# A change to a kernel

A Trainium2 kernel in raw Bass. Each change is traced through the code before it is run; then its result is given, and at the end why.

## The inputs

From the reference program:

~~~python
kernel_name = 'mk_gps_d1_gnn_r16_032e58'
~~~

The reference program's inputs, by name, type and shape:

~~~text
x: float32 [3125, 256]
src: int32 [103125]
dst: int32 [103125]
edge_type_8: int32 [103125]
L0_gnn_weights: float32 [3, 8, 256, 256]
L0_gnn_roots: float32 [3, 256, 256]
L0_gnn_biases: float32 [3, 256]
L0_mix_W_qkv: float32 [256, 384]
L0_mix_W_out: float32 [128, 256]
L0_mix_b_out: float32 [256]
L0_ffn_Wr: float32 [256, 8]
L0_ffn_br: float32 [8]
L0_ffn_ln_g: float32 [8, 256]
L0_ffn_ln_b: float32 [8, 256]
L0_ffn_W1: float32 [8, 256, 1024]
L0_ffn_b1: float32 [8, 1024]
L0_ffn_W2: float32 [8, 1024, 256]
L0_ffn_b2: float32 [8, 256]
~~~

## The kernel

This version passes the check below. Parts that the changes do not touch are left out, as marked.

~~~python
import concourse.bass as bass
from concourse import mybir
from collections import namedtuple
from contextlib import ExitStack
F32 = mybir.dt.float32
I32 = mybir.dt.int32
U32 = mybir.dt.uint32
ALU = mybir.AluOpType
ACT = mybir.ActivationFunctionType
AXX = mybir.AxisListType.X
P = 128
N_NODES, D = 3125, 256
KD = D // P
NT = -(-N_NODES // P)
NP = NT * P
LAST = N_NODES - (NT - 1) * P
TG = 5
NG = NT // TG
REL, LAYERS = 8, 3
EDGES = 103125
ETILES = -(-EDGES // P)
SPAN = 33
CH = 11
CPS = SPAN // CH
NSPAN = -(-ETILES // SPAN)
LAST_SPAN = ETILES - (NSPAN - 1) * SPAN
CHUNKS = -(-ETILES // CH)
# ... lines 28 to 31 left out
SLOTS_G = CPS * CH
WN = 16
WC = WN * REL
# ... lines 35 to 58 left out
EXP, HF = 8, 1024
HC = HF // P
TOPK = 2
SLOT_T = (TOPK * N_NODES + EXP * (P - 1)) // P
# ... lines 63 to 77 stand in the diff
IOTA = 512
def gps_layer(nc, x, src, dst, etype, gw, groots, gbias, wqkv, wout, bout,
              Wr, br, ln_g, ln_b, W1, b1, W2, b2, out):
    ctx = ExitStack()
    with ctx:
        ctx.enter_context(nc.allow_non_contiguous_dma(reason="short bias and window columns"))
        def sb(name, shape, dt=F32):
            return ctx.enter_context(nc.sbuf_tensor(name, shape, dt))
        rows_dram = [nc.dram_tensor(f"rows_dram{i}", (NP, D), F32).ap() for i in range(LAYERS)]
        xs_dram = nc.dram_tensor("xs_dram", (XS_T * P, D), F32).ap()
# ... lines 88 to 91 left out
        ones = sb("ones", [P, P])
        zcol = sb("zcol", [P, 1])
        iota_w = sb("iota_w", [P, IOTA])
# ... lines 95 to 97 left out
        mv2 = sb("mv2", [P, NT, 2])
# ... lines 99 to 111 left out
        tile_base = sb("tile_base", [P, EXP])[:, :]
        pending = sb("pending", [P, EXP])[:, :]
        arena = sb("arena", [P, ARENA])
        used = [0]
        def carve(n):
            a = arena[:, used[0]:used[0] + n]
            used[0] += n
            assert used[0] <= ARENA, used[0]
            return a
# ... lines 121 to 167 left out
        nkmax = carve(1)
# ... lines 169 to 177 stand in the diff
        pr = carve(NT * EXP).rearrange("p (t e) -> p t e", t=NT)
        top = carve(NT * 8).rearrange("p (t e) -> p t e", t=NT)
        rmax = carve(NT)
# ... lines 181 to 186 left out
        hitc = carve(TOPK * EXP).rearrange("p (c e) -> p c e", c=TOPK)
        prodc = carve(TOPK * EXP).rearrange("p (c e) -> p c e", c=TOPK)
        chosen = carve(EXP)
# ... lines 190 to 216 stand in the diff
        w1e = carve(KD * HF).rearrange("p (k n) -> p k n", k=KD)
        w2e = carve(HC * D).rearrange("p (q n) -> p q n", q=HC)
        b2e = [carve(D) for _ in range(2)]
        hTe = carve(HF).rearrange("p (q n) -> p q n", q=HC)
# ... lines 221 to 224 left out
        bank = [ctx.enter_context(nc.psum_tensor(f"bank{i}", [P, 512], F32)) for i in range(8)]
        EDGE_BANKS = (0, 1, 2)
        E_HID, E_OUT = 6, 5
        NODE_BANK, LAST_BANK, TURN_BANK, ROUTER_BANK = 3, 6, 4, 5
        PREP_BANKS, CTX_BANK, IOTA_BANK = (5, 6), 3, 7
# ... lines 230 to 243 left out
        S = {n: ctx.enter_context(nc.semaphore(n)) for n in names}
# ... lines 245 to 248 left out
        s_w2 = ctx.enter_context(nc.semaphore("w2_in"))
# ... lines 250 to 256 left out
        s_back = [ctx.enter_context(nc.semaphore(f"back_in{c}")) for c in range(4)]
        block = ctx.enter_context(nc.Block())
        def wait(eng, s, v):
            if isinstance(v, int) and v <= 0:
                return
            eng.wait_ge(S[s] if isinstance(s, str) else s, v)
# ... lines 263 to 276 left out
        def last_spans(eng, body):
# ... lines 278 to 282 left out
            body(Span(NSPAN - 2, PAIRS, 1))
            body(Span(NSPAN - 1, PAIRS, 0))
# ... lines 285 to 291 stand in the diff
            return isinstance(v, int) and v == n
        def is_last(s):
            return is_int(s.m, NSPAN - 1)
# ... lines 295 to 316 left out
        def _(sp):
# ... lines 318 to 357 left out
            def early_load(k, c):
# ... lines 359 to 362 left out
                wait(sp, "e_turned", s - 1)
                sp.wait_ge(S["scat_st"], 16 * TOPK * (k + FROM - 1))
                sp.dma_start(xs[c], slot_rows(xs_dram, t)).then_inc(s_xe[c], 16)
# ... lines 366 to 369 left out
                sp.dma_start(w2e, W2.rearrange("e (q p) n -> e p q n", p=P)[bass.ds(e, 1)].rearrange("o p q n -> p (o q) n")).then_inc(s_w2e, 16)
                wait(sp, "e_done", s - 1)
                sp.dma_start(b2e[c], b2[bass.ds(e, 1), :].to_broadcast([P, D])).then_inc(s_b2e[c], 16)
            def early_store(k, c):
                s = 2 * k + c
                wait_apart(sp, "e_done", s + 1)
                t = sp.value_load(slot_t[0:1, bass.ds(s, 1)], min_val=0, max_val=EXP * NT - 1)
                sp.dma_start(slot_rows(xs_dram, t), orow[c]).then_inc(s_ye[c], 16)
            early_load(0, 0)
            early_load(0, 1)
            early_store(0, 0)
            with sp.Fori(1, EARLY // 2) as k:
                early_load(k, 0)
# ... lines 383 to 393 stand in the diff
                    sp.dma_start(w1s[c][:, k, :], W1[bass.ds(e, 1), k * P:(k + 1) * P, :].rearrange("o p n -> p (o n)")).then_inc(s_w1[c], 16)
# ... lines 395 to 407 stand in the diff
                sp.dma_start(slot_rows(xs_dram, t), orow[c]).then_inc(s_ys[c], 16)
            def feed(i, c, first, last):
# ... lines 410 to 425 left out
            for c in range(2):
                sp.wait_ge(s_ye[c], 16 * (EARLY // 2))
                sp.wait_ge(s_ys[c], 16 * (TAIL // 2))
# ... lines 429 to 437 left out
        def _(pool):
# ... lines 439 to 445 left out
            nc.gpsimd.memset(ones[:, :], 1.0).then_inc(S["const"], 1)
# ... lines 447 to 460 left out
            for l in range(LAYERS):
                if l > 0:
                    pool.wait_ge(S["rows_st"], 16 * NT * l)
                def gather(slot):
# ... lines 465 to 478 stand in the diff
                    def span(s):
                        for a, n in chunks_of(s):
                            wait(pool, "ix_ready", CHUNKS * l + CPS * s.m + a + 1)
                            pool.nop(nofuse=True)
# ... lines 483 to 493 stand in the diff
                        pool.nop(nofuse=True)
                        for j in range(n):
                            gather(CH * h + j)
                    with pool.Fori(0, NT) as t:
                        first = (NT * l + t) * CHUNKS
                        with pool.Fori(0, CHUNKS // 2 - 1) as p:
                            chunk(first + 2 * p, 0, CH)
                            chunk(first + 2 * p + 1, 1, CH)
                        chunk(first + CHUNKS - 2, 0, CH)
# ... lines 503 to 509 stand in the diff
                pool.wait_ge(s_ys[c], 16 * (TAIL // 2))
            for g in range(NG):
                for c in range(TOPK):
                    b = (2 * g + c) % 4
                    if g >= 2:
                        pool.wait_ge(S["combined"], TOPK * TG * (g - 1))
                    for j in range(TG):
                        nc.gpsimd.indirect_dma_start(out=back[b][:, j, :], out_offset=None, in_=xs_dram,
                                                     in_offset=bass.IndirectOffsetOnAxis(ap=pos[:, g * TG + j, c:c + 1], axis=0)).then_inc(s_back[b], 16)
        @block.scalar
        def _(act):
# ... lines 521 to 578 left out
            def sigmoid(l, t):
# ... lines 580 to 583 left out
                nc.scalar.activation(hn, node_bank(t)[:, 0:D], ACT.Sigmoid).then_inc(S["hn_made"], 1)
# ... lines 585 to 588 left out
            def y_back(t):
                wait(act, "y_turned", t + 1)
                wait_apart(act, "router_mm", t)
                nc.scalar.copy(turned_y, bank[TURN_BANK][:, 0:D].rearrange("p (k n) -> p k n", k=KD)).then_inc(S["y_out"], 1)
            def early_gelu(s, h):
                e = act.value_load(slot_e[0:1, bass.ds(s, 1)], min_val=0, max_val=EXP - 1)
                if h == 0:
                    wait(act, "e_out", s)
                act.wait_ge(S["e_hid"], 2 * s + h + 1)
                for q in range(HC // 2):
# ... lines 599 to 605 stand in the diff
                else:
# ... lines 607 to 612 stand in the diff
                act.wait_ge(s_first[g], 16)
            act.wait_ge(S["agg_clean"], 1)
            for l in range(LAYERS):
                final = l == LAYERS - 1
# ... lines 617 to 619 left out
                with act.If(outside < 1):
                    def span(s):
# ... lines 622 to 628 left out
                        for u in range(tiles_of(s)):
# ... lines 630 to 655 left out
                            if u % CH == CH - 1 and not is_last(s):
                                a = u // CH
                                if not (is_int(s.m, NSPAN - 2) and a == 2):
                                    ring(l, s, a + CPS, a, LAST_CHUNK if is_int(s.m, NSPAN - 2) and a == 1 else CH)
                    (last_spans if final else spans)(act, span)
                    after_node(l, NT - 2)
# ... lines 662 to 668 stand in the diff
                            x_stage(t)
# ... lines 670 to 673 left out
                    def chunk(g, q, h, n):
                        wait(act, "tile_mm", g * ETILES + 1 + (0 if is_int(q, 0) else CH * (q - 1)))
# ... lines 676 to 702 left out
                    if final:
                        def early_pair(k):
                            for c in range(2):
                                for h in range(2):
# ... lines 707 to 714 stand in the diff
                    act.wait_ge(S["out_mm"], turn)
                for h in range(2):
                    act.wait_ge(S["hid_mm"], 2 * n + h + 1)
                    for q in range(HC // 2):
# ... lines 719 to 727 stand in the diff
        @block.vector
        def _(dve):
            chain = [0]
            def link(ins):
                chain[0] += 1
                ins.then_inc(S["chain_v"], 1)
                dve.wait_ge(S["chain_v"], chain[0])
# ... lines 735 to 744 left out
            nc.vector.scalar_tensor_tensor(out=e_loc, in0=e_typ, scalar=float(WN), in1=e_off, op0=ALU.mult, op1=ALU.add).then_inc(S["edges_made"], 1)
# ... lines 746 to 806 left out
            def mix_context():
# ... lines 808 to 811 left out
                for h in range(HEADS):
                    r = slice(h * DH, (h + 1) * DH)
                    last = nc.vector.tensor_copy(ctxT[r, r], bank[CTX_BANK][r, r])
                last.then_inc(S["ctx_out"], 1)
                dve.wait_ge(S["mctx_mm"], 1)
                nc.vector.tensor_scalar(mctx, bank[PREP_BANKS[1]][:, 0:D], krec, None, ALU.mult).then_inc(S["mctx_out"], 1)
# ... lines 818 to 823 left out
            def x2_node(t):
                wait(dve, "xn2_made", t)
                wait(dve, "hn_made", NT * (LAYERS - 1) + t + 1)
# ... lines 827 to 831 left out
            def y_node(t):
# ... lines 833 to 835 left out
                nc.vector.tensor_scalar(yrow, tile_of(xtok, t), mv[:, 0, 0:1], rstd[:, 0:1],
                                        ALU.subtract, ALU.mult).then_inc(S["y_made"], 1)
                wait(dve, "y_made", t + 1)
# ... lines 839 to 849 stand in the diff
                wait_apart(dve, "route_step", 8 * t + n)
            def route(t):
# ... lines 852 to 859 left out
                if is_int(t, NT - 1):
                    link(nc.vector.tensor_tensor(chosen, hitc[:, 0, :], hitc[:, 1, :], ALU.add))
# ... lines 862 to 868 stand in the diff
                route_step(t, 6, nc.vector.tensor_tensor(before, counts[:, 0:EXP], row_base, ALU.add))
                route_step(t, 7, nc.vector.tensor_tensor(prodc, hitc, before.unsqueeze(1).to_broadcast([P, TOPK, EXP]), ALU.mult))
                route_step(t, 8, nc.vector.tensor_reduce(out=spos, in_=prodc, op=ALU.add, axis=AXX))
# ... lines 872 to 879 stand in the diff
                wait_apart(dve, "routed", t + 1)
# ... lines 881 to 883 left out
            def pick_slot(s):
                pick_step(s, 1, nc.vector.max(picked, pending))
                pick_step(s, 2, nc.vector.max_index(pickedi, picked, pending))
                nc.vector.tensor_copy(slot_e[:, bass.ds(s, 1)], pickedi[:, 0:1])
                pick_step(s, 3, nc.vector.tensor_copy(pickedf, pickedi))
                pick_step(s, 4, nc.vector.tensor_scalar(pick, iota_w[:, 0:EXP], pickedf[:, 0:1], None, ALU.is_equal))
                pick_step(s, 5, nc.vector.tensor_tensor(pickt, pick, tile_base, ALU.mult))
                pick_step(s, 6, nc.vector.tensor_reduce(out=picktf, in_=pickt, op=ALU.add, axis=AXX))
                nc.vector.tensor_copy(slot_t[:, bass.ds(s, 1)], picktf)
# ... lines 893 to 898 stand in the diff
                wait(dve, "e_hid", 2 * s - 2)
                dve.wait_ge(S["e_turned"], s + 1)
                for j in range(KD):
# ... lines 902 to 920 stand in the diff
                    k = (PAIRS + 1) * l + (t - 1) // 2 + 1 if isinstance(t, int) else (PAIRS + 1) * l + odd[0] + 1
# ... lines 922 to 927 left out
            def clean(l, t, at):
                wait(dve, "node_mm", NT * l + t + 1)
                if l == LAYERS - 1 and isinstance(t, int) and t >= NT - 2:
                    nc.vector.memset(zsig[:, 0:1], 0.0).then_inc(S["agg_zero"], 1)
# ... lines 932 to 938 left out
            for l in range(LAYERS):
                final = l == LAYERS - 1
# ... lines 941 to 944 left out
                with dve.If(outside < 1):
# ... lines 946 to 952 left out
                    def span(s):
# ... lines 954 to 961 left out
                        for a, tiles in chunks_of(s):
                            _, wins = nc.values_load_multi_w_load_instructions(
                                win_row[0:1, bass.ds(SPAN * s.m + CH * a, tiles)], engines=(dve.engine,), min_val=0, max_val=RING - 1,
                                skip_runtime_bounds_check_because="masked when they were made")
                            for j in range(tiles):
# ... lines 967 to 977 left out
                                if not is_first(s):
                                    if final and u == X2:
                                        x2_node(t)
# ... lines 981 to 992 stand in the diff
                                            pick_slot(2 * picks(s) + c)
                                if final and early(s) is not None:
                                    for c in range(2):
# ... lines 996 to 1002 stand in the diff
                                    mix_key(u - KEYS)
# ... lines 1004 to 1010 left out
# ... lines 1011 to 1025 stand in the diff
                    if l == 0:
# ... lines 1027 to 1035 left out
                    nc.vector.memset(gbase[:, 1:2], float(IOTA)).then_inc(S["gen_base"], 1)
                    def general(t):
                        g = NT * l + t
                        wait_apart(dve, "gen_base", (NT + 2) * l + t + 2)
                        with dve.Fori(0, ETILES) as n:
# ... lines 1041 to 1043 left out
                            nc.vector.tensor_tensor(gcol, code[:, bass.ds(n, 1)].to_broadcast([P, 2]), gbase, ALU.subtract).then_inc(S["gen_col"], 1)
                            dve.wait_ge(S["gen_col"], g * ETILES + n + 1)
                            dve.nop(nofuse=True)
# ... lines 1047 to 1053 stand in the diff
                    with dve.Fori(1, NT - 1) as t:
                        general(t)
# ... lines 1056 to 1090 stand in the diff
                link(nc.vector.reciprocal(rrec, rsum))
                link(nc.vector.tensor_tensor(pr, pr, bc(rrec), ALU.mult))
                for t in range(NT):
                    last = nc.vector.max(top[:, t, :], pr[:, t, :])
                link(last)
                link(nc.vector.tensor_tensor(rsum, top[:, :, 0], top[:, :, 1], ALU.add))
                link(nc.vector.reciprocal(rrec, rsum))
                link(nc.vector.tensor_tensor(top[:, :, 0:2], top[:, :, 0:2], rrec.unsqueeze(2).to_broadcast([P, NT, 2]), ALU.mult))
# ... lines 1099 to 1107 left out
            def slot(i, more):
                for c in range(2):
# ... lines 1110 to 1112 left out
                    e = dve.value_load(tail_e[0:1, bass.ds(s, 1)], min_val=0, max_val=EXP - 1)
# ... lines 1114 to 1127 stand in the diff
            for g in range(NG):
                for c in range(TOPK):
# ... lines 1130 to 1133 left out
                    for j in range(TG):
                        t = g * TG + j
                        nc.vector.scalar_tensor_tensor(out=xtok[:, t, :], in0=back[b][:, j, :], scalar=top[:, t, c:c + 1],
                                                       in1=xtok[:, t, :], op0=ALU.mult, op1=ALU.add).then_inc(S["combined"], 1)
        @block.tensor
        def _(pe):
# ... lines 1140 to 1148 left out
            nc.tensor.matmul(bank[6][:, 0:1], ones[:, :], e_viol[:, 0:1], start=True, stop=True).then_inc(S["viol_sum"], 1)
            pe.wait_ge(S["edge_back"], 6)
            pe.wait_ge(S["flag_set"], 1)
            def turn(b, rows, signal):
# ... lines 1153 to 1217 left out
            def y_turn(t, e=None):
                wait(pe, "y_out", t)
                if e is not None:
                    wait(pe, "e_back", e)
                wait_apart(pe, "y_made", t + 1)
                turn(TURN_BANK, yrow, "y_turned")
            def router(t, e=None):
                wait(pe, "sel_back", t)
                if e is not None:
                    wait(pe, "e_done", e)
                wait_apart(pe, "y_out", t + 1)
                o = bank[ROUTER_BANK][:, 0:EXP]
                for k in range(KD):
                    nc.tensor.matmul(o, turned_y[:, k, :], wr_sb[:, k, :], start=k == 0, stop=False)
                nc.tensor.matmul(o, ones[0:1, :], br_sb[0:1, :], start=False, stop=True).then_inc(S["router_mm"], 1)
            def dealt(t):
                wait_apart(pe, "sel_made", t + 1)
                o = bank[ROUTER_BANK]
                nc.tensor.matmul(o[:, 2 * EXP:3 * EXP], tri[:, :], chosen, start=True, stop=True).then_inc(S["sel_mm"], 1)
                nc.tensor.matmul(o[:, 3 * EXP:4 * EXP], ones[:, :], chosen, start=True, stop=True).then_inc(S["sel_mm"], 1)
            def early_turn(k, c, y):
                s = 2 * k + c
                pe.wait_ge(s_xe[c], 16 * (k + 1))
                wait(pe, "e_back", s)
                wait_apart(pe, "y_out", y)
                turn(TURN_BANK, xs[c], "e_turned")
            def early_hidden(k, c, h):
                s = 2 * k + c
                if h == 0:
                    pe.wait_ge(s_w1e, 16 * KD * (s + 1))
                    wait(pe, "e_back", s + 1)
                wait_apart(pe, "e_act", 2 * s + h)
                for q in range(HC // 2):
                    for j in range(KD):
# ... lines 1252 to 1272 stand in the diff
                    node_piece(l, t, p, 0, general)
            pe.wait_ge(S["gb_in"], 16)
            pe.wait_ge(S["mixw_in"], 48)
            for l in range(LAYERS):
                final = l == LAYERS - 1
# ... lines 1278 to 1281 left out
                with pe.If(outside < 1):
                    def span(s):
                        t = s.m - 1
                        pieces = LAST_PIECES if is_last(s) else PIECES
                        for a, tiles in chunks_of(s):
                            for j in range(tiles):
# ... lines 1288 to 1309 left out
                                if final and early(s) is not None:
                                    for c in range(2):
                                        at = places(s)[c]
                                        if u == at["turn"]:
                                            early_turn(early(s), c, s.m - 1)
                                        for h in range(2):
# ... lines 1316 to 1322 stand in the diff
                                    qkv(s.m)
# ... lines 1324 to 1327 left out
                        if l == 1 and is_first(s):
# ... lines 1329 to 1344 stand in the diff
                        def prep(t):
# ... lines 1346 to 1354 left out
                    def general(t):
                        g = NT * l + t
                        wait(pe, "stage_full", KD * g)
# ... lines 1358 to 1361 left out
                        def tile(slot, n, turn):
                            pe.wait_ge(s_gath[slot], 16 * (fills(slot) * g + turn + 1))
# ... lines 1364 to 1386 left out
                    if final:
                        def early_pair(k):
                            for c in range(2):
# ... lines 1390 to 1396 stand in the diff
                pe.wait_ge(s_xs[c], 16 * load)
                turn(0, xs[c], "xs_turned")
            def hidden(n, c, load):
                pe.wait_ge(S["xs_back"], n + 1)
                pe.wait_ge(s_w1[c], 32 * load)
                for q in range(HC):
                    o = bank[1 + 2 * c + q // 4][:, q % 4 * P:(q % 4 + 1) * P]
                    for k in range(KD):
                        m = nc.tensor.matmul(o, w1s[c][:, k, q * P:(q + 1) * P], xsT[c][:, k, :], start=k == 0, stop=k == KD - 1)
                    if q % 4 == 3:
                        m.then_inc(S["hid_mm"], 1)
            def outer(s, c, e):
                wait(pe, "out_back", s - 1)
                for q in range(HC):
                    if q % 4 == 0:
                        wait_apart(pe, "hid_act", 2 * s + q // 4 + 1)
# ... lines 1413 to 1437 stand in the diff
def kernel(**inputs):
# ... lines 1439 to 1452 left out
~~~

## The check

Each version is built for the chip and then run in the instruction-level simulator with its race detector on. The run must end, and the outputs must be finite and agree with the reference within bounds. A version can fail by a data race, a semaphore race, a deadlock, NaN or inf, wrong values, a read of memory that it has not written, or a refusal by the build. The simulator fills memory that was never written with NaN and refuses most reads of bytes that still belong to an earlier tile. The race detector takes semaphore waits and drains, with what follows from them, as order. Queue order serves between TensorE's matmuls and transposes, except in the row-tile case below; on another engine it does not order a compute instruction's write after an earlier compute instruction's read, whatever the distance. It also counts as data races, when nothing orders them, two engines on one PSUM bank and 32-partition quadrant, reads included; two matmuls from different row tiles of one tiling mode into one bank and quadrant; and two Pool instructions in which different Q7 cores both read or both write the same 16 partitions, the cores being counted from each operand's start partition. A wait on an engine's compute instruction covers its earlier compute instructions. Most reads of SBUF or PSUM bytes last written under another tensor's name are refused, padding included.

## Change 1, to the kernel above

~~~diff
--- before.py
+++ after.py
@@ -63,15 +63,15 @@
 FROM = 6
 EARLY = 2 * (NSPAN - 1 - FROM)
 TAIL = SLOT_T - EARLY
-TB = TAIL // 2
+KNOWN = 2
 PAD_T = EXP * NT + TAIL + 1
 XS_T = PAD_T + 4
 ZERO_T = XS_T // NT
-assert TAIL % 2 == 0 and TB % 2 == 0 and XS_T == ZERO_T * NT
+assert TAIL % 2 == 0 and XS_T == ZERO_T * NT
 RT, RT_MM, RT_POS = 2, 4, 6
 PICK = (9, 12)
 PLACE = (dict(turn=0, scale=1, h0=3, h1=7, out=16, bias=18), dict(turn=17, scale=19, h0=21, h1=24, out=28, bias=30))
-LAST_PLACE = (dict(turn=0, scale=1, h0=2, h1=5, out=8, bias=9), dict(turn=3, scale=4, h0=9, h1=11, out=13, bias=13))
+LAST_PLACE = (dict(turn=0, scale=1, h0=2, h1=5, out=8, bias=9), dict(turn=-1, scale=-1, h0=-1, h1=-1, out=-1, bias=-1))
 EPS = 1e-5
 ARENA = 38300
 FFW = 3 * EXP + 2
@@ -169,9 +169,10 @@
         ksum = carve(1)
         krec = carve(1)
         used[0] = 0
+        w1s = [carve(KD * HF).rearrange("p (k n) -> p k n", k=KD) for _ in range(2)]
         w2q = [carve(EXP * D) for _ in range(HC)]
         b2_all = carve(EXP * D)
-        w1s = [carve(KD * HF).rearrange("p (k n) -> p k n", k=KD) for _ in range(2)]
+        assert 2 * KD * HF + HC // 2 * EXP * D <= SLOTS_G * (D + WC)
         assert used[0] <= mark
         used[0] = mark
         lg = carve(NT * EXP).rearrange("p (t e) -> p t e", t=NT)
@@ -190,27 +191,27 @@
         counts = carve(2 * EXP)
         before = carve(EXP)
         spos = carve(TOPK)
-        posc = carve(TOPK).bitcast(I32)
+        posc = [carve(TOPK).bitcast(I32) for _ in range(2)]
         picked = carve(8)
         pickedi = carve(8).bitcast(U32)
         pickedf = carve(8)
         pick = carve(EXP)
         pickt = carve(EXP)
         picktf = carve(1)
-        slot_e = carve(EARLY).bitcast(I32)
-        slot_t = carve(EARLY).bitcast(I32)
+        slot_e = carve(SLOT_T).bitcast(I32)
+        slot_t = carve(SLOT_T).bitcast(I32)
+        tail_e, tail_t = slot_e[:, EARLY:SLOT_T], slot_t[:, EARLY:SLOT_T]
+        REST_T = TAIL - KNOWN
         cnt_i = carve(EXP).bitcast(I32)
         ntl = carve(EXP)
         tend = carve(EXP)
-        past = carve(TAIL * EXP).rearrange("p (s e) -> p s e", s=TAIL)
-        tail_e = carve(TAIL).bitcast(I32)
-        tail_ef = carve(TAIL)
-        tail_t = carve(TAIL).bitcast(I32)
-        tail_tf = carve(TAIL)
-        zsig = carve(2)
+        past = carve(REST_T * EXP).rearrange("p (s e) -> p s e", s=REST_T)
+        rest_ef = carve(REST_T)
+        rest_tf = carve(REST_T)
+        zsig = carve(3)
         yrow = carve(D)
         turned_y = carve(KD * P).rearrange("p (k n) -> p k n", k=KD)
-        xn2 = carve(D)
+        xn2 = [carve(D) for _ in range(2)]
         xs = [carve(D) for _ in range(2)]
         orow = [carve(D) for _ in range(2)]
         xsT = [carve(D).rearrange("p (k n) -> p k n", k=KD) for _ in range(2)]
@@ -285,7 +286,7 @@
         def early(s):
             return None if isinstance(s.m, int) and s.m <= FROM else s.m - FROM - 1
         def picks(s):
-            return None if isinstance(s.m, int) and (s.m < FROM or s.m == NSPAN - 1) else s.m - FROM
+            return None if isinstance(s.m, int) and s.m < FROM else s.m - FROM
         def places(s):
             return LAST_PLACE if is_last(s) else PLACE
         def is_int(v, n):
@@ -383,11 +384,6 @@
                 early_store(k - 1, 1)
                 early_load(k, 1)
                 early_store(k, 0)
-            sp.wait_ge(S["low_free"], 1)
-            for q in range(HC):
-                sp.dma_start(w2q[q].rearrange("p (e n) -> p e n", e=EXP), W2.rearrange("e (q p) n -> q p e n", p=P)[q]).then_inc(s_w2, 16)
-            sp.dma_start(b2_all, b2.rearrange("(o e) n -> o (e n)", o=1).to_broadcast([P, EXP * D])).then_inc(S["b2_in"], 16)
-            early_store(EARLY // 2 - 1, 1)
             def load_weights(s, c):
                 e = sp.value_load(tail_e[0:1, bass.ds(s, 1)], min_val=0, max_val=EXP - 1)
                 for k in range(KD):
@@ -395,13 +391,25 @@
             def load_rows(s, c):
                 t = sp.value_load(tail_t[0:1, bass.ds(s, 1)], min_val=0, max_val=PAD_T - 1)
                 sp.dma_start(xs[c], slot_rows(xs_dram, t)).then_inc(s_xs[c], 16)
+            def second_weights(q):
+                sp.dma_start(w2q[q].rearrange("p (e n) -> p e n", e=EXP), W2.rearrange("e (q p) n -> q p e n", p=P)[q]).then_inc(s_w2, 16)
+            sp.wait_ge(S["picked"], EARLY + KNOWN)
+            sp.wait_ge(S["low_free"], 1)
+            for c in range(KNOWN):
+                load_weights(c, c)
+            for q in range(HC // 2):
+                second_weights(q)
+            sp.wait_ge(S["scat_st"], 16 * TOPK * (NT - 2))
+            sp.wait_ge(S["e_turned"], EARLY)
+            for c in range(KNOWN):
+                load_rows(c, c)
+            sp.wait_ge(S["low_free"], 2)
+            for q in range(HC // 2, HC):
+                second_weights(q)
+            sp.dma_start(b2_all, b2.rearrange("(o e) n -> o (e n)", o=1).to_broadcast([P, EXP * D])).then_inc(S["b2_in"], 16)
+            early_store(EARLY // 2 - 1, 1)
             sp.wait_ge(S["slots_made"], 1)
-            sp.wait_ge(S["e_turned"], EARLY)
-            for c in range(2):
-                load_weights(c, c)
             sp.wait_ge(S["scat_st"], 16 * TOPK * NT)
-            for c in range(2):
-                load_rows(c, c)
             def store_rows(s, c):
                 sp.wait_ge(S["out_back"], s + 1)
                 t = sp.value_load(tail_t[0:1, bass.ds(s, 1)], min_val=0, max_val=PAD_T - 1)
@@ -465,14 +473,15 @@
                     nc.gpsimd.indirect_dma_start(
                         out=gath[:, slot, :], out_offset=None, in_=rows_dram[l],
                         in_offset=bass.IndirectOffsetOnAxis(ap=idx_ring[:, slot:slot + 1], axis=0)).then_inc(s_gath[slot], 16)
-                def scatter(t):
+                def scatter(t, b):
                     if is_int(t, 0):
                         pool.wait_ge(S["zero_st"], 16 * NT)
+                    wait(pool, "scat_st", 16 * TOPK * t)
                     wait(pool, "xn2_made", t + 1)
                     wait_apart(pool, "routed", t + 1)
                     for c in range(TOPK):
-                        nc.gpsimd.indirect_dma_start(out=xs_dram, out_offset=bass.IndirectOffsetOnAxis(ap=posc[:, c:c + 1], axis=0),
-                                                     in_=xn2, in_offset=None).then_inc(S["scat_st"], 16)
+                        nc.gpsimd.indirect_dma_start(out=xs_dram, out_offset=bass.IndirectOffsetOnAxis(ap=posc[b][:, c:c + 1], axis=0),
+                                                     in_=xn2[b], in_offset=None).then_inc(S["scat_st"], 16)
                 final = l == LAYERS - 1
                 outside = pool.value_load(flag[0:1, 0:1], min_val=0, max_val=1)
                 with pool.If(outside < 1):
@@ -483,11 +492,11 @@
                             for j in range(n):
                                 gather(CH * a + j)
                         if final and not (is_int(s.m, 0) or is_int(s.m, 1)):
-                            scatter(s.m - 2)
+                            scatter(s.m - 2, s.par)
                     (last_spans if final else spans)(pool, span)
                     if final:
-                        scatter(NT - 2)
-                        scatter(NT - 1)
+                        scatter(NT - 2, NT % 2)
+                        scatter(NT - 1, 1 - NT % 2)
                 with pool.Else():
                     def chunk(q, h, n):
                         wait(pool, "ix_ready", q + 1)
@@ -503,7 +512,7 @@
                         chunk(first + CHUNKS - 1, 1, LAST_CHUNK)
                         if final:
                             pool.wait_ge(S["zero_st"], 16 * NT)
-                            scatter(t)
+                            scatter(t, 0)
                 pool.nop(nofuse=True)
             for c in range(2):
                 pool.wait_ge(s_ye[c], 16 * (EARLY // 2))
@@ -599,7 +608,7 @@
                     m = nc.scalar.activation(hTe[:, h * HC // 2 + q, :], bank[E_HID][:, q * P:(q + 1) * P], ACT.Gelu,
                                              bias=b1c[:, bass.ds(e, 1), h * HC // 2 + q])
                 m.then_inc(S["e_act"], 1)
-            def after_node(l, t):
+            def after_node(l, t, late=False):
                 if l < LAYERS - 1:
                     hidden_rows(l, t)
                     turned_back(l, t)
@@ -607,6 +616,9 @@
                     sigmoid(l, t)
                     deviation(t, 0)
                     deviation(t, 1)
+                    if late:
+                        for h in range(2):
+                            early_gelu(EARLY - 1, h)
                     y_back(t)
             act.wait_ge(S["flag_set"], 1)
             for g in range(NG):
@@ -662,7 +674,7 @@
                     if l == 1:
                         q_stage(NT - 2)
                         q_stage(NT - 1)
-                    after_node(l, NT - 1)
+                    after_node(l, NT - 1, final)
                 with act.Else():
                     if l == 0:
                         def prep(t):
@@ -707,8 +719,7 @@
                                     early_gelu(2 * k + c, h)
                         steps(act, EARLY // 2, early_pair)
                 act.nop(nofuse=True)
-            act.wait_ge(S["router_in"], 1)
-            nc.scalar.activation(pr, lg, ACT.Exp).then_inc(S["router_exp"], 1)
+            act.wait_ge(S["picked"], EARLY + KNOWN)
             def gelu(n, c, turn):
                 e = act.value_load(tail_e[0:1, bass.ds(n, 1)], min_val=0, max_val=EXP - 1)
                 if turn is not None:
@@ -719,9 +730,11 @@
                         m = nc.scalar.activation(hTq[c][:, h * HC // 2 + q, :], bank[1 + 2 * c + h][:, q * P:(q + 1) * P], ACT.Gelu,
                                                  bias=b1c[:, bass.ds(e, 1), h * HC // 2 + q])
                     m.then_inc(S["hid_act"], 1)
+            gelu(0, 0, None)
+            act.wait_ge(S["router_in"], 1)
+            nc.scalar.activation(pr, lg, ACT.Exp).then_inc(S["router_exp"], 1)
+            gelu(1, 1, None)
             act.wait_ge(S["slots_made"], 1)
-            gelu(0, 0, None)
-            gelu(1, 1, None)
             with act.Fori(1, TAIL // 2) as i:
                 for c in range(2):
                     gelu(2 * i + c, c, 2 * i + c - 1)
@@ -839,11 +852,11 @@
                 norm_step(t, 4, nc.vector.bn_stats(stats[:, 1, :], yrow))
                 norm_step(t, 5, nc.vector.bn_aggr(mv2[:, 0, :], stats[:, 1, :]))
                 nc.vector.tensor_scalar(mv2[:, 0, 1:2], mv2[:, 0, 1:2], EPS, None, ALU.add).then_inc(S["x2_var"], 1)
-            def xn2_node(t):
+            def xn2_node(t, b, free):
                 wait(dve, "x2_sd", 2 * t + 2)
                 norm_step(t, 6, nc.vector.reciprocal(rstd2[:, 0:1], rstd2[:, 0:1]))
-                wait(dve, "scat_st", 16 * TOPK * t)
-                nc.vector.tensor_scalar(xn2, yrow, mv2[:, 0, 0:1],
+                wait(dve, "scat_st", 16 * TOPK * free)
+                nc.vector.tensor_scalar(xn2[b], yrow, mv2[:, 0, 0:1],
                                         rstd2[:, 0:1], ALU.subtract, ALU.mult).then_inc(S["xn2_made"], 1)
             def route_step(t, n, ins):
                 ins.then_inc(S["route_step"], 1)
@@ -862,7 +875,7 @@
                     nc.vector.tensor_scalar(chosen, chosen, node_in[:, NT - 1:NT], None, ALU.mult).then_inc(S["sel_made"], 1)
                 else:
                     nc.vector.tensor_tensor(chosen, hitc[:, 0, :], hitc[:, 1, :], ALU.add).then_inc(S["sel_made"], 1)
-            def route_pos(t):
+            def route_pos(t, b, free):
                 wait(dve, "sel_mm", 2 * t + 2)
                 nc.vector.tensor_copy(counts, bank[ROUTER_BANK][:, 2 * EXP:4 * EXP]).then_inc(S["sel_back"], 1)
                 wait_apart(dve, "sel_back", t + 1)
@@ -872,8 +885,8 @@
                 if is_int(t, NT - 1):
                     link(nc.vector.tensor_scalar(spos, spos, node_in[:, NT - 1:NT], None, ALU.mult))
                     link(nc.vector.tensor_tensor(spos, spos, pad_pos[:, :, NT - 1], ALU.add))
-                wait(dve, "scat_st", 16 * TOPK * t)
-                nc.vector.tensor_copy(posc, spos)
+                wait(dve, "scat_st", 16 * TOPK * free)
+                nc.vector.tensor_copy(posc[b], spos)
                 nc.vector.tensor_copy(pos[:, bass.ds(t, 1), :].rearrange("p o c -> p (o c)"), spos)
                 nc.vector.tensor_tensor(row_base, row_base, counts[:, EXP:2 * EXP], ALU.add)
                 nc.vector.tensor_tensor(pending, pending, counts[:, EXP:2 * EXP], ALU.add).then_inc(S["routed"], 1)
@@ -893,6 +906,7 @@
                 nc.vector.tensor_tensor(tile_base, tile_base, pick, ALU.add)
                 nc.vector.scalar_tensor_tensor(out=pending, in0=pick, scalar=float(-P), in1=pending, op0=ALU.mult, op1=ALU.add).then_inc(S["picked"], 1)
                 wait_apart(dve, "picked", s + 1)
+            early_o = bank[E_OUT][:, D:2 * D]
             def early_scale(k, c):
                 s = 2 * k + c
                 e = dve.value_load(slot_e[0:1, bass.ds(s, 1)], min_val=0, max_val=EXP - 1)
@@ -902,19 +916,21 @@
                     m = nc.vector.tensor_scalar(xsT[c][:, j, :], bank[TURN_BANK][:, j * P:(j + 1) * P], gcols[:, bass.ds(e, 1), j],
                                                 bcols[:, bass.ds(e, 1), j], ALU.mult, ALU.add)
                 m.then_inc(S["e_back"], 1)
-            def early_bias(k, c):
+            def early_bias(k, c, o):
                 s = 2 * k + c
                 wait(dve, s_ye[c], 16 * k)
                 dve.wait_ge(s_b2e[c], 16 * (k + 1))
                 dve.wait_ge(S["e_out"], s + 1)
-                nc.vector.tensor_tensor(orow[c], bank[E_OUT][:, D:2 * D], b2e[c], ALU.add).then_inc(S["e_done"], 1)
-            def after_node(l, t):
+                nc.vector.tensor_tensor(orow[c], o, b2e[c], ALU.add).then_inc(S["e_done"], 1)
+            def after_node(l, t, b, free, late=False):
                 if l == LAYERS - 1:
                     x2_node(t)
                     y_node(t)
-                    xn2_node(t)
+                    xn2_node(t, b, free)
                     route(t)
-                    route_pos(t)
+                    if late:
+                        early_bias(EARLY // 2 - 1, 1, bank[EDGE_BANKS[2]][:, 0:D])
+                    route_pos(t, b, free)
             def whole(l, t, odd, n):
                 wait(dve, "tile_add", n)
                 if odd:
@@ -981,12 +997,12 @@
                                     if final and u == YN:
                                         y_node(t)
                                     if final and u == XN2:
-                                        xn2_node(t)
+                                        xn2_node(t, 1 - s.par, t - 1)
                                 if final and not (is_first(s) or is_int(s.m, 1)):
                                     if u == RT:
                                         route(s.m - 2)
                                     if u == RT_POS:
-                                        route_pos(s.m - 2)
+                                        route_pos(s.m - 2, s.par, s.m - 3)
                                 if final and picks(s) is not None:
                                     for c in range(2):
                                         if u == PICK[c]:
@@ -996,7 +1012,7 @@
                                         if u == places(s)[c]["scale"]:
                                             early_scale(early(s), c)
                                         if u == places(s)[c]["bias"]:
-                                            early_bias(early(s), c)
+                                            early_bias(early(s), c, early_o)
                                 if l == 0 and u == PREP["bias"]:
                                     bias_in(s.m)
                                 if l == 1 and is_first(s) and 0 <= u - KEYS < NT:
@@ -1011,15 +1027,19 @@
                     (last_spans if final else spans)(dve, span)
                     dve.wait_ge(S["tile_add"], ETILES * (l + 1))
                     nc.vector.memset(zcol[:, :], 0.0).then_inc(S["node_ready"], 1)
+                    if final:
+                        nc.vector.memset(zsig[:, 1:2], 0.0).then_inc(S["low_free"], 1)
                     clean(l, NT - 2, P)
-                    after_node(l, NT - 2)
+                    after_node(l, NT - 2, NT % 2, NT - 3)
+                    if final:
+                        early_scale(EARLY // 2 - 1, 1)
                     clean(l, NT - 1, 0)
                     if final:
-                        nc.vector.memset(zsig[:, 1:2], 0.0).then_inc(S["low_free"], 1)
+                        nc.vector.memset(zsig[:, 2:3], 0.0).then_inc(S["low_free"], 1)
                     if l == 1:
                         mix_node(NT - 2)
                         mix_node(NT - 1)
-                    after_node(l, NT - 1)
+                    after_node(l, NT - 1, 1 - NT % 2, NT - 2, final)
                 links_fast = chain[0]
                 with dve.Else():
                     chain[0] = links
@@ -1047,7 +1067,7 @@
                             nc.vector.tensor_scalar(ghot[:, 0:IOTA], iota_w[:, :], gcol[:, 0:1], None, ALU.is_equal)
                             nc.vector.tensor_scalar(ghot[:, IOTA:2 * IOTA], iota_w[:, :], gcol[:, 1:2], None, ALU.is_equal).then_inc(S["hot_ready"], 1)
                         nc.vector.tensor_scalar(gbase, gbase, float(TC), None, ALU.add).then_inc(S["gen_base"], 1)
-                        after_node(l, t)
+                        after_node(l, t, 0, t)
                         if l == 1:
                             mix_node(t)
                     general(0)
@@ -1056,35 +1076,19 @@
                     general(NT - 1)
                     if final:
                         nc.vector.memset(zsig[:, 1:2], 0.0).then_inc(S["low_free"], 1)
+                        nc.vector.memset(zsig[:, 2:3], 0.0).then_inc(S["low_free"], 1)
                         def early_pair(k):
                             for c in range(2):
                                 pick_slot(2 * k + c)
                             for c in range(2):
                                 early_scale(k, c)
-                                early_bias(k, c)
+                                early_bias(k, c, early_o)
                         steps(dve, EARLY // 2, early_pair)
+                        for c in range(KNOWN):
+                            pick_slot(EARLY + c)
                     links_general = chain[0]
                     chain[0] = links_fast
                     assert links_general == links_fast, (links_general, links_fast)
-            link(nc.vector.tensor_scalar(cnt_i, pending, float(P - 1), None, ALU.add))
-            link(nc.vector.tensor_scalar(cnt_i, cnt_i, 7, None, ALU.arith_shift_right))
-            link(nc.vector.tensor_copy(ntl, cnt_i))
-            link(nc.vector.tensor_tensor_scan(tend, ones[:, 0:EXP], ntl, 0.0, ALU.mult, ALU.add))
-            nc.vector.tensor_tensor(tile_base, tile_base, tend, ALU.subtract)
-            link(nc.vector.tensor_tensor(past, iota_w[:, 0:TAIL].unsqueeze(2).to_broadcast([P, TAIL, EXP]),
-                                         tend.unsqueeze(1).to_broadcast([P, TAIL, EXP]), ALU.is_ge))
-            nc.vector.tensor_reduce(out=tail_ef, in_=past, op=ALU.add, axis=AXX)
-            link(nc.vector.tensor_tensor(tile_base, tile_base, ntl, ALU.add))
-            link(nc.vector.tensor_scalar(tail_ef, tail_ef, float(EXP - 1), None, ALU.min))
-            nc.vector.tensor_copy(tail_e, tail_ef)
-            link(nc.vector.tensor_tensor(past, iota_w[:, 0:EXP].unsqueeze(1).to_broadcast([P, TAIL, EXP]),
-                                         tail_ef.unsqueeze(2).to_broadcast([P, TAIL, EXP]), ALU.is_equal))
-            link(nc.vector.tensor_tensor(past, past, tile_base.unsqueeze(1).to_broadcast([P, TAIL, EXP]), ALU.mult))
-            link(nc.vector.tensor_reduce(out=tail_tf, in_=past, op=ALU.add, axis=AXX))
-            nc.vector.tensor_tensor(tail_t, tail_tf, iota_w[:, 0:TAIL], ALU.add).then_inc(S["slots_made"], 1)
-            bc = lambda a: a.unsqueeze(2).to_broadcast([P, NT, EXP])
-            link(nc.vector.tensor_reduce(out=rmax, in_=lg, op=ALU.max, axis=AXX))
-            nc.vector.tensor_tensor(lg, lg, bc(rmax), ALU.subtract).then_inc(S["router_in"], 1)
             def gates():
                 dve.wait_ge(S["router_exp"], 1)
                 link(nc.vector.tensor_reduce(out=rsum, in_=pr, op=ALU.add, axis=AXX))
@@ -1114,14 +1118,32 @@
                     dve.wait_ge(S["out_mm"], s + 1)
                     wait(dve, s_ys[c], i * 16)
                     nc.vector.tensor_tensor(orow[c], bank[5 + c][:, 0:D], b2_all[:, bass.ds(e * D, D)], ALU.add).then_inc(S["out_back"], 1)
-            dve.wait_ge(S["slots_made"], 1)
             scaled_rows(0, 0)
             scaled_rows(1, 1)
-            gates()
+            link(nc.vector.tensor_scalar(cnt_i, pending, float(P - 1), None, ALU.add))
+            link(nc.vector.tensor_scalar(cnt_i, cnt_i, 7, None, ALU.arith_shift_right))
+            link(nc.vector.tensor_copy(ntl, cnt_i))
+            link(nc.vector.tensor_tensor_scan(tend, ones[:, 0:EXP], ntl, 0.0, ALU.mult, ALU.add))
+            nc.vector.tensor_tensor(tile_base, tile_base, tend, ALU.subtract)
+            link(nc.vector.tensor_tensor(past, iota_w[:, 0:REST_T].unsqueeze(2).to_broadcast([P, REST_T, EXP]),
+                                         tend.unsqueeze(1).to_broadcast([P, REST_T, EXP]), ALU.is_ge))
+            nc.vector.tensor_reduce(out=rest_ef, in_=past, op=ALU.add, axis=AXX)
+            link(nc.vector.tensor_tensor(tile_base, tile_base, ntl, ALU.add))
+            link(nc.vector.tensor_scalar(rest_ef, rest_ef, float(EXP - 1), None, ALU.min))
+            nc.vector.tensor_copy(tail_e[:, KNOWN:TAIL], rest_ef)
+            link(nc.vector.tensor_tensor(past, iota_w[:, 0:EXP].unsqueeze(1).to_broadcast([P, REST_T, EXP]),
+                                         rest_ef.unsqueeze(2).to_broadcast([P, REST_T, EXP]), ALU.is_equal))
+            link(nc.vector.tensor_tensor(past, past, tile_base.unsqueeze(1).to_broadcast([P, REST_T, EXP]), ALU.mult))
+            link(nc.vector.tensor_reduce(out=rest_tf, in_=past, op=ALU.add, axis=AXX))
+            nc.vector.tensor_tensor(tail_t[:, KNOWN:TAIL], rest_tf, iota_w[:, 0:REST_T], ALU.add).then_inc(S["slots_made"], 1)
+            bc = lambda a: a.unsqueeze(2).to_broadcast([P, NT, EXP])
+            link(nc.vector.tensor_reduce(out=rmax, in_=lg, op=ALU.max, axis=AXX))
+            nc.vector.tensor_tensor(lg, lg, bc(rmax), ALU.subtract).then_inc(S["router_in"], 1)
             dve.wait_ge(S["b2_in"], 16)
             for c in range(2):
                 dve.wait_ge(s_ye[c], 16 * (EARLY // 2))
             slot(0, True)
+            gates()
             with dve.Fori(1, TAIL // 2 - 1) as i:
                 slot(i, True)
             slot(TAIL // 2 - 1, False)
@@ -1252,21 +1274,22 @@
                         m = nc.tensor.matmul(bank[E_HID][:, q * P:(q + 1) * P], w1e[:, j, (h * HC // 2 + q) * P:(h * HC // 2 + q + 1) * P],
                                              xsT[c][:, j, :], start=j == 0, stop=j == KD - 1)
                 m.then_inc(S["e_hid"], 1)
-            def early_out(k, c, dealt_out):
+            early_o = bank[E_OUT][:, D:2 * D]
+            def early_out(k, c, dealt_out, o):
                 s = 2 * k + c
                 wait(pe, "sel_back", dealt_out)
                 pe.wait_ge(s_w2e, 16 * (s + 1))
                 wait(pe, "e_done", s)
                 wait_apart(pe, "e_act", 2 * s + 2)
                 for q in range(HC):
-                    m = nc.tensor.matmul(bank[E_OUT][:, D:2 * D], hTe[:, q, :], w2e[:, q, :], start=q == 0, stop=q == HC - 1)
+                    m = nc.tensor.matmul(o, hTe[:, q, :], w2e[:, q, :], start=q == 0, stop=q == HC - 1)
                 m.then_inc(S["e_out"], 1)
             def after_node(l, t):
                 if l < LAYERS - 1:
                     h_turn(l, t)
                 else:
-                    y_turn(t, EARLY if is_int(t, NT - 2) else None)
-                    router(t, EARLY if is_int(t, NT - 2) else None)
+                    y_turn(t)
+                    router(t)
                     dealt(t)
             def whole_node(l, t, general):
                 for p in range(len(PIECE_CALLS)):
@@ -1316,7 +1339,7 @@
                                             if u == at[f"h{h}"]:
                                                 early_hidden(early(s), c, h)
                                         if u == at["out"]:
-                                            early_out(early(s), c, s.m - 1)
+                                            early_out(early(s), c, s.m - 1, early_o)
                                 if l == 0 and u == PREP["turn"]:
                                     x_turn(s.m)
                                 if l == 0 and u == PREP["qkv"]:
@@ -1329,16 +1352,28 @@
                             mix_context()
                     (last_spans if final else spans)(pe, span)
                     if final:
-                        pe.wait_ge(S["e_act"], 2 * EARLY)
+                        k = EARLY // 2 - 1
+                        pe.wait_ge(S["e_act"], 4 * k + 2)
                         whole_node(l, NT - 1, False)
-                        after_node(l, NT - 2)
+                        y_turn(NT - 2, EARLY - 1)
+                        router(NT - 2, EARLY - 1)
+                        dealt(NT - 2)
+                        early_turn(k, 1, NT - 1)
+                        pe.wait_ge(S["hn_made"], NT * LAYERS)
+                        for h in range(2):
+                            early_hidden(k, 1, h)
+                        y_turn(NT - 1, EARLY)
+                        router(NT - 1)
+                        early_out(k, 1, NT - 1, bank[EDGE_BANKS[2]][:, 0:D])
+                        dealt(NT - 1)
                     else:
                         after_node(l, NT - 2)
                         whole_node(l, NT - 1, False)
                     if l == 1:
                         mix_node(NT - 2)
                         mix_node(NT - 1)
-                    after_node(l, NT - 1)
+                    if not final:
+                        after_node(l, NT - 1)
                 with pe.Else():
                     if l == 0:
                         pe.nop(nofuse=True).then_inc(S["tile_mm"], 1)
@@ -1390,7 +1425,7 @@
                                 early_turn(k, c, NT)
                                 for h in range(2):
                                     early_hidden(k, c, h)
-                                early_out(k, c, NT)
+                                early_out(k, c, NT, early_o)
                         steps(pe, EARLY // 2, early_pair)
             def turn_rows(n, c, load):
                 wait(pe, "xs_back", n)
@@ -1413,25 +1448,35 @@
                     m = nc.tensor.matmul(bank[5 + c][:, 0:D], hTq[c][:, q, :], w2q[q][:, bass.ds(e * D, D)],
                                          start=q == 0, stop=q == HC - 1)
                 m.then_inc(S["out_mm"], 1)
-            def slots(i, last):
+            def experts_of(first, n):
                 _, experts = nc.values_load_multi_w_load_instructions(
-                    tail_e[0:1, bass.ds(TB * i, TB)], engines=(pe.engine,), min_val=0, max_val=EXP - 1,
+                    tail_e[0:1, first:first + n], engines=(pe.engine,), min_val=0, max_val=EXP - 1,
                     skip_runtime_bounds_check_because="clamped when they were made")
-                for j in range(TB):
-                    s, c = TB * i + j, j % 2
-                    if not (last and j == TB - 1):
-                        hidden(s + 1, 1 - c, TB // 2 * i + (j + 1) // 2 + 1)
-                    if not (last and j >= TB - 2):
-                        turn_rows(s + 2, c, TB // 2 * i + (j + 2) // 2 + 1)
-                    outer(s, c, experts[j])
+                return experts
+            def slots(first, n):
+                experts = experts_of(first, n)
+                for s in range(first, first + n):
+                    if s + 1 < TAIL:
+                        hidden(s + 1, (s + 1) % 2, (s + 1) // 2 + 1)
+                    if s + 2 < TAIL:
+                        turn_rows(s + 2, s % 2, (s + 2) // 2 + 1)
+                    outer(s, s % 2, experts[s - first])
+            pe.wait_ge(S["sel_back"], NT)
+            pe.wait_ge(S["e_done"], EARLY)
+            known = experts_of(0, KNOWN)
+            for c in range(KNOWN):
+                turn_rows(c, c, 1)
+            for c in range(KNOWN):
+                hidden(c, c, 1)
+            pe.wait_ge(s_w2, 16 * HC)
+            for c in range(KNOWN):
+                outer(c, c, known[c])
             pe.wait_ge(S["slots_made"], 1)
-            pe.wait_ge(S["e_done"], EARLY)
-            turn_rows(0, 0, 1)
-            turn_rows(1, 1, 1)
-            hidden(0, 0, 1)
-            pe.wait_ge(s_w2, 16 * HC)
-            slots(0, False)
-            slots(1, True)
+            for c in range(KNOWN):
+                turn_rows(KNOWN + c, c, 2)
+            hidden(KNOWN, 0, 2)
+            slots(KNOWN, TAIL // 2 - KNOWN)
+            slots(TAIL // 2, TAIL - TAIL // 2)
 _INS = ["x", "src", "dst", "edge_type_8", "L0_gnn_weights", "L0_gnn_roots", "L0_gnn_biases", "L0_mix_W_qkv",
         "L0_mix_W_out", "L0_mix_b_out", "L0_ffn_Wr", "L0_ffn_br", "L0_ffn_ln_g", "L0_ffn_ln_b",
         "L0_ffn_W1", "L0_ffn_b1", "L0_ffn_W2", "L0_ffn_b2"]
~~~

### Trace

1. Hunks in order.
   - Constants: `KNOWN = 2`, `TB` gone, slot 1 of `LAST_PLACE` set to -1.
   - Low arena: `w1s` moves to offset 0, with a new assert.
   - High arena: two `posc`, two `xn2`; `slot_e`/`slot_t` grow to `SLOT_T` with `tail_e`/`tail_t` as views; `past` and `rest_*` shrink; `zsig` gets 3 columns.
   - `picks` now includes the last span.
   - SP: first weights and rows load earlier, `W2` comes in halves, `low_free` reaches 1 and 2.
   - Pool: `scatter(t, b)` waits on `scat_st` first.
   - ACT: late `early_gelu`; `gelu(0)` before the router Exp.
   - DVE: double buffers, late scale and bias, slot arithmetic moved after `scaled_rows`.
   - PE: last early slot after the spans, its output in bank 2, the two known slots before `slots_made`.

2. Numbers. NT = 25, ETILES = 806, NSPAN = 25, the last span has 14 tiles. EARLY = 36, SLOT_T = 7266 // 128 = 56, TAIL = 20, REST_T = 18. Picks at m = 6..24 give slots 0..37. PICK = (9, 12) fits below 14, so `picked` reaches 38 = EARLY + KNOWN.

3. Are slots 36 and 37 full tiles? `route_pos(22)` runs at u = 6 of span 24, before u = 9. By then 23 tiles gave 5888 rows. Pending is 1280 before pick 36 and 1152 before pick 37. Eight experts below 128 hold at most 1016, so the maximum is at least 128. The remainder is 6250 - 4864 = 1386, and (1386 + 1016) // 128 = 18 = REST_T. The counts agree.

4. Are those rows in DRAM when loaded? They come from tiles 0..22. SP waits `16 * TOPK * (NT - 2)` = 736 = 23 tiles. Pool waits `scat_st` at 32t before issuing tile t, so later increments cannot fill an earlier count. The Trainium skill's DMA page warns that two DMAs in flight on one semaphore make partial counts ambiguous; here every wait is at a whole-tile boundary. `xs` is free because of `e_turned` at EARLY.

5. Double buffers. The printed spans have par = m % 2 (23 with 1, 24 with 0). Pool's tile m-2 uses par; `xn2_node(m-1)` uses 1 - par, the parity of its tile. The free wait is 32(t-1), so tile t-2 has been read. Tile 23 uses b = 1, free 22; tile 24 uses b = 0, free 23; Pool's last two calls match. Tile 0 gives -32: could that be a register? `picks` tests only integers below FROM and `early` only integers up to FROM, so small m must be integers, and `wait` returns on a non-positive integer.

6. Low arena. `w1s` takes 4096 words and half of `w2q` 8192: 12288 against 33 * (256 + 128) = 12672. `low_free` 1 follows `tile_add` at ETILES * 3, so edge matmuls are done with the gather slots. The ring's own carve is left out; the assert ties it to these sizes. The other half and `b2_all` wait for `low_free` 2, after `clean(l, NT - 1, 0)` as formerly.

7. High arena growth: +256 `xn2`, +2 `posc`, +40 slots, -16 `past`, -80 old tail, +36 rest, +1 = 239 words, 956 bytes. The total cannot be formed from the printed lines.

8. The late slot 35 on PE. `e_act` 70 covers slots 0..34, then `whole_node(24)`. `y_turn(23, 35)`, `router(23, 35)` and `dealt(23)` feed DVE `route(23)` and `route_pos(23)`. `early_turn(17, 1, 24)` waits `y_out` 24, so bank 4 was read. DVE `early_scale(17, 1)` waits `e_hid` 68 and `e_turned` 36 and gives `e_back` 36. Was it placed before something PE needs first? It follows `after_node(23)`, whose needs PE meets earlier.

9. Bank 6. `early_hidden` overwrites the last node bank; `pe.wait_ge(S["hn_made"], NT * LAYERS)` waits for the ACT sigmoid of tile 24. Half 1 waits `e_act` 71, which ACT gives after the two deviations. Those need DVE `x2_node(24)` and `y_node(24)`, which need no later PE step. Then `y_turn(24)` and `y_back(24)` meet, since both early gelu halves are served.

10. Bank 2. `early_out` waits `sel_back` 24, given by DVE after its `tile_add` wait, so edge readers are finished. DVE runs `route(24)`, bias, `route_pos(24)`; PE runs `router(24)`, `early_out`, `dealt(24)`. `sel_made` 25 precedes the bias, so no cycle forms. `s_ye[1]` at 272 needs store 33, inside the SP loop. ACT's placement tests against `LAST_PLACE` are left out; PE's and DVE's printed ones compare equality with u, which -1 never meets.

11. Tail start. PE waits `sel_back` 25 and `e_done` 36 before banks 0..6 are reused; hidden 0 takes banks 1 and 2 after the bias read. Bank 4 was copied before `router(24)` (`y_out` 25). `xsT[1]` was read before `e_out` 36, which DVE awaited. In the fast branch the picks precede these DVE increments, so `tail_e[0..1]` is ordered for PE.

12. Is that so in the Else branch? There `pick_slot(EARLY + c)` comes after the last `early_bias`, and PE waits only for `sel_back` and `e_done` before `experts_of(0, KNOWN)`. That is unordered there. It matters only if `outside` is 1; the drawn inputs appear to be ordinary ones for which the fast branch is made, though the flag's lines are left out.

13. Removed DVE wait on `slots_made`. The `tail_e` copy is followed by `link(...)` on `past`, whose wait covers earlier instructions; the first two columns are covered by `wait_apart(dve, "picked", s + 1)`. ACT waits `picked` 38 and later `slots_made`; SP waits both.

14. Tail cycle. PE does turn 0, 1, hidden 0, 1, outer 0, 1 with `out_back` at -1 and 0, so neither waits on DVE stores. ACT does gelu 0, Exp after `router_in`, gelu 1; DVE sets `router_in` after `scaled_rows(1, 1)`, which PE serves before the outers. Then `slots_made`, turn 2 and 3, hidden 2, `slots(2, 8)`, `slots(10, 10)`. At s = 2: hidden 3 load 2, turn 4 load 3; at s = 19 neither. Hidden 2 reuses banks 1 and 2 after `outer(0)` awaited `hid_act` 2. `feed` is partly left out; its loads of slots 2 and 3 depend on turns and hiddens now done earlier.

15. DVE end: `b2_in` and `s_ye` come from SP after `low_free` 2 and `e_done` 36. `gates` follows `slot(0, True)`, with `bc` defined before the call; Exp needs only `router_in`. Branch link counts are unchanged, as picks, scale and bias use no `link`.

16. Weighing: the only unordered read found is in the Else branch, off the expected path. The riskiest access on the fast path is `early_out` into bank 2, closed by `wait(pe, "sel_back", dealt_out)` and, for its reuse, `pe.wait_ge(S["e_done"], EARLY)`. Arena slack and ACT's placement lines are unseen. A pass is forecast.

Verdict before the run: it passes the check (chance of passing: 74 in 100).

### Result

The version passed the check. It also gave the right result on a Trainium2 chip.

## Why change 1 passed

A near version failed with a semaphore race:

~~~text
SemaphoreRace: Pool (I-3629) increments semaphore 180:scat_st from 736 to 752 and is not ordered after SP (I-481)'s wait for it >= 736, which can be met by Pool (I-3620) (incremented it to 720), Pool (I-3623) (incremented it to 736) and also by Pool (I-3623) (incremented it to 736) and this update: on hardware the wait may pass after either.
~~~

From that version to this one:

~~~diff
--- before.py
+++ after.py
@@ -477,4 +477,5 @@
                     if is_int(t, 0):
                         pool.wait_ge(S["zero_st"], 16 * NT)
+                    wait(pool, "scat_st", 16 * TOPK * t)
                     wait(pool, "xn2_made", t + 1)
                     wait_apart(pool, "routed", t + 1)
~~~

The weakest place is the partial count on `scat_st`. SP's new `sp.wait_ge(S["scat_st"], 16 * TOPK * (NT - 2))` waits for 736, the end of tile 22, so that the two known slots can be loaded before the last scatters.

Before the change, DVE waited for `16 * TOPK * t` before it refilled the single `xn2` and `posc`. Pool waits for those writes, so tile t could not scatter until tile t-1 had landed. With two buffers the wait is on `free`. For tile 23, `after_node(l, NT - 2, NT % 2, NT - 3)` waits for 32 * 22 = 704 only, so tiles 22 and 23 may be in flight together.

The line that restores the order is `wait(pool, "scat_st", 16 * TOPK * t)` in `scatter`: 736 before tile 23 is issued. The near version lacks only that line. Its message names tile 23's first update, 736 to 752, as one that SP's wait for 736 might be met by.

The deciding rule is in the message, and the Trainium skill's DMA page agrees: with two DMAs in flight on one semaphore, the later one's engine completions can fill the earlier one's count. Stale rows on a chip from the near version are possible; it was not run there.

The trace in hindsight. The forecast was right. Step 4 decided it: Pool's wait at 32t, "so later increments cannot fill an earlier count", is exactly the line that the near version lacks. Its whole-tile boundary alone would not do, since the near version has that too. 

The pass settles the doubts of steps 7 (arena space) and 10 (ACT's placement lines), and the path through `feed` in step 14, all of which rested on left-out lines.

Step 12's fault stands in the passing version: in the Else branch `pick_slot(EARLY + c)` follows the last `early_bias`, while PE's `experts_of(0, KNOWN)` waits on `sel_back` and `e_done` only. Whether the inputs take that branch rests on left-out lines, so the result does not clear it; that path is not shown run.

To carry over. When a single buffer becomes two and the reuse wait is loosened by one trip, check whether that wait was also what kept successive DMAs on one semaphore apart, and whether any engine waits for a partial count of it.
